# A change to a kernel

A Trainium2 kernel in raw Bass. Each change is traced through the code before it is run; then its result is given, and at the end why.

## The inputs

From the reference program:

~~~python
kernel_name = 'mk_macaron_d1_jaxref_r8_326379'
_drawn_inputs = setup_inputs
def setup_inputs(seed: int=0):
    np.random.seed(seed)
    _w = jnp.asarray
    def _L0_attn_setup():
        import jax, jax.numpy as jnp
        import numpy as np
        H = 16
        G = 4
        MAX_POS = 128
        key = jax.random.key(seed)
        ks = jax.random.split(key, 6)
        B, T, D = (8, 128, 128)
        hd = D // H
        s = 0.02
        return {'x': jax.random.normal(ks[0], (B, T, D), jnp.float32), 'Wq': jax.random.normal(ks[1], (D, D), jnp.float32) * s, 'Wk': jax.random.normal(ks[2], (hd * G, D), jnp.float32) * s, 'Wv': jax.random.normal(ks[3], (hd * G, D), jnp.float32) * s, 'Wo': jax.random.normal(ks[4], (D, D), jnp.float32) * s, 'E': jax.random.normal(ks[5], (2 * MAX_POS - 1, hd), jnp.float32) * s}
    _L0_attn_in = _L0_attn_setup()
    def _L0_ffn_setup():
        import jax, jax.numpy as jnp
        import numpy as np
        D_MODEL = 128
        M = 64
        INNER = 16
        key = jax.random.key(seed)
        ks = jax.random.split(key, 9)
        def init(k, shape, fan_in):
            bound = 1.0 / np.sqrt(fan_in)
            return jax.random.uniform(k, shape, jnp.float32, -bound, bound)
        x = jax.random.normal(ks[0], (16, 512, D_MODEL), dtype=jnp.float32)
        Win = init(ks[1], (D_MODEL, M), D_MODEL)
        bin_ = init(ks[2], (M,), D_MODEL)
        W1 = init(ks[3], (M, INNER), 1)
        b1 = init(ks[4], (M, INNER), 1)
        W2 = init(ks[5], (M, INNER), INNER)
        b2 = init(ks[6], (M,), INNER)
        Wout = init(ks[7], (M, D_MODEL), M)
        bout = init(ks[8], (D_MODEL,), M)
        return {'x': x, 'Win': Win, 'bin_': bin_, 'W1': W1, 'b1': b1, 'W2': W2, 'b2': b2, 'Wout': Wout, 'bout': bout}
    _L0_ffn_in = _L0_ffn_setup()
    _d = {'L0_attn_x': _L0_attn_in['x'], 'L0_attn_Wq': _L0_attn_in['Wq'], 'L0_attn_Wk': _L0_attn_in['Wk'], 'L0_attn_Wv': _L0_attn_in['Wv'], 'L0_attn_Wo': _L0_attn_in['Wo'], 'L0_attn_E': _L0_attn_in['E'], 'L0_ffn_Win': _L0_ffn_in['Win'], 'L0_ffn_bin_': _L0_ffn_in['bin_'], 'L0_ffn_W1': _L0_ffn_in['W1'], 'L0_ffn_b1': _L0_ffn_in['b1'], 'L0_ffn_W2': _L0_ffn_in['W2'], 'L0_ffn_b2': _L0_ffn_in['b2'], 'L0_ffn_Wout': _L0_ffn_in['Wout'], 'L0_ffn_bout': _L0_ffn_in['bout']}
    _x0 = _d['L0_attn_x']
    _d['L0_attn_x'] = jax.random.normal(jax.random.fold_in(jax.random.key(seed), 1), (2, 1024, 128), dtype=_x0.dtype)
    del _x0
    return _d
def setup_inputs(seed=0):
    import zlib
    import numpy as np
    out = dict(_drawn_inputs(seed))
    spreads = {}
    factors = {'L0_attn_Wq': 8.0,
     'L0_attn_Wk': 8.0,
     'L0_attn_Wv': 8.0,
     'L0_attn_Wo': 8.0,
     'L0_attn_E': 8.0,
     'L0_ffn_bin_': 8.0}
    for name, (base, spread) in spreads.items():
        noise = np.random.default_rng([zlib.crc32(name.encode()), seed]).standard_normal(out[name].shape)
        drawn = base * np.exp(spread * noise) if base else spread * noise
        out[name] = jnp.asarray(drawn.astype(out[name].dtype))
    for name, factor in factors.items():
        out[name] = (out[name] * factor).astype(out[name].dtype)
    return out
~~~

## The kernel

This version passes the check below. Parts that the changes do not touch are left out, as marked.

~~~python
from contextlib import ExitStack
import concourse.bass as bass
from concourse import mybir
F32 = mybir.dt.float32
BF16 = mybir.dt.bfloat16
ALU = mybir.AluOpType
ACT = mybir.ActivationFunctionType
AX_X = mybir.AxisListType.X
P = 128
B, T, D = 2, 1024, 128
H, G, HD = 16, 4, 8
REACH = 127
NE = 2 * REACH + 1
M, INNER = 64, 16
EPS = 1e-5
NT = B * T // P
QT = T // P
UNITS = B * H // 2
SETS = 4
BANK = 512
# ... lines 21 to 31 stand in the diff
SLOTS = UNITS * QT
BODY = SETS * QT
LOOP_FROM = QT
LOOPS = (SLOTS - Q_LEAD - LOOP_FROM) // BODY
# ... lines 36 to 52 left out
def slot_no(at, times=1, plus=0):
    return at[0] * (BODY * times) + (at[1] * times + plus)
def unit_no(at, times=1, plus=0):
    return at[0] * (SETS * times) + (at[1] // QT * times + plus)
def key_tile(at):
# ... lines 58 to 76 stand in the diff
        ident = sb("ident", [P, P], F32)
# ... lines 78 to 102 stand in the diff
        k_set = sb("k_set", [P, SETS, 2, T], BF16)
        v_set = sb("v_set", [P, SETS, QT, 32], F32)
        qe_stage = sb("qe_stage", [P, 2, QT, QEW], F32)
# ... lines 106 to 117 left out
        def part(cols, dt=F32):
            words = cols if dt == F32 else cols // 2
# ... lines 120 to 156 stand in the diff
        var_ready = sem("var_ready")
        rstd_ready = sem("rstd_ready")
# ... lines 159 to 162 left out
        x_biased_ready = sem("x_biased_ready")
        s_in_psum = sem("s_in_psum")
# ... lines 165 to 175 stand in the diff
        k_in_psum = sem("k_in_psum")
        v_in_psum = sem("v_in_psum")
# ... lines 178 to 189 stand in the diff
        bias_loaded = [sem(f"bias_loaded{h}") for h in range(2)]
        q_last_ready = sem("q_last_ready")
# ... lines 192 to 200 left out
        st_ready = sem("st_ready")
# ... lines 202 to 211 left out
        x2_ready = sem("x2_ready")
        out_stored = sem("out_stored")
        pool_passed = sem("pool_passed")
# ... lines 215 to 278 stand in the diff
                v = ap[bass.ds(u, 1)]
                if len(v.shape) == 3:
                    return v.rearrange("o a b -> (o a) b")
                return v.rearrange("o a b c -> (o a) b c")
            def store_and_skew(u, s, h):
                sp.wait_ge(qe_staged, 8 * u + 4 * h + 4)
                hold(sp, sp_passed)
                wait(sp, bias_loaded[h], 16 * u)
                hold(sp, sp_passed)
                z = 2 * s + h
                dst = qe_dram[z, P:P + T * QEW].rearrange("(t p w) -> p t w", p=P, w=QEW)
                sp.dma_start(dst, qe_stage[:, h, :, :]).then_inc(qe_stored[h], 16)
                sp.wait_ge(qe_stored[h], 16 * u + 16)
                hold(sp, sp_passed)
                wait(sp, st_ready, 4 * QT * (u - SETS + 1))
                hold(sp, sp_passed)
                src = bass.AP(qe_dram.tensor, z * SLOT + P - 1, [[QEW - 1, P], [P * QEW, QT], [1, WIN]])
                sp.dma_start(bias[:, s, h, :, :], src).then_inc(bias_loaded[h], 16)
            def max_rows(u, s):
                sp.wait_ge(max_step, 5 * u + 5)
                hold(sp, sp_passed)
                for h in range(2):
                    for i in range(3):
                        row = HB * h + KS + i
# ... lines 303 to 323 stand in the diff
            sp.wait_ge(out_stored, 64)
        @block.gpsimd
        def _(pool):
            pool.memset(ident[:], 0.0).then_inc(ident_zero, 1)
            pool.wait_ge(ident_zero, 1)
            pool.affine_select(out=ident[:], in_=ident[:], compare_op=ALU.not_equal, fill=1.0, base=0,
# ... lines 330 to 370 stand in the diff
                hold(pool, pool_passed)
                pool.tensor_copy(q_last[:, h, :], qe_stage[:, h, :, NE - 1:NE].rearrange("p t o -> p (t o)")
                                 ).then_inc(q_last_ready, 1)
            def fix(u, s, h):
# ... lines 375 to 382 left out
                last = q_last[:, h, :].rearrange("p (t o) -> p t o", o=1).broadcast_to([P, QT, P])
# ... lines 384 to 388 left out
            def step(i, j, static):
                if within(static, 2, UNITS):
                    keep_last(i + 2, 1)
                    fix(i + 2, (j + 2) % SETS, 1)
                if within(static, 3, UNITS):
                    keep_last(i + 3, 0)
                    fix(i + 3, (j + 3) % SETS, 0)
            for i in range(-3, 1):
                step(i, i % SETS, i)
            with pool.Fori(0, LOOPS) as turn:
                for j in range(SETS):
# ... lines 400 to 411 stand in the diff
                for c in (0, 2):
                    act.wait_ge(xnt_in_psum, 4 * f + c + 1)
# ... lines 414 to 437 stand in the diff
                wait(act, qe_stored[h], unit_no(at, 16))
                wait(act, q_last_ready, unit_no(at, 2, h - 1))
                act.copy(qe_stage[:, h, 2 * pair:2 * pair + 2, :].rearrange("p t w -> p (t w)"),
                         ps[:, MISC, :]).then_inc(qe_staged, 1)
            def slot(at, static):
                if within(static, 0):
                    for t in range(4):
                        act.wait_ge(st_ready, slot_no(at, 4, t + 1))
# ... lines 446 to 452 left out
            for c in (0, 2):
                act.wait_ge(at_in_psum, c + 1)
                act.copy(xn_t[:, c * BANK:(c + 1) * BANK], ps[:, c, :]).then_inc(at_by_act, 1)
            xn_t_copy(2)
            ffn(1)
# ... lines 458 to 477 stand in the diff
                    dve.bn_aggr(mean_var[:, t, :], stats[:, t, :]).then_inc(mean_ready, 1)
                dve.wait_ge(mean_ready, NT * (f + 1))
                dve.tensor_scalar(var_eps, mean_var[:, :, 1:2].rearrange("p t o -> p (t o)"), EPS, None,
                                  ALU.add).then_inc(var_ready, 1)
                dve.wait_ge(rstd_ready, f + 1)
                for t in range(NT):
                    dve.tensor_scalar(xn[:, t, :], src[:, t, :], mean_var[:, t, 0:1], rstd[:, t:t + 1],
                                      ALU.subtract, ALU.mult).then_inc(xn_ready, 1)
                for c in (1, 3):
                    dve.wait_ge(xnt_in_psum, 4 * f + c + 1)
# ... lines 488 to 509 stand in the diff
                    dve.scalar_tensor_tensor(out=dst[:, 4 * c:4 * c + 4, :].rearrange("p t d -> p (t d)"),
# ... lines 511 to 527 stand in the diff
                dve.tensor_copy(q_split[:, 0, cols], q32[:, cols]).then_inc(q_split_step, 1)
                dve.wait_ge(q_split_step, 5 * b + 1)
                dve.tensor_tensor(q_rest[:, cols], q32[:, cols], q_split[:, 0, cols],
                                  ALU.subtract).then_inc(q_split_step, 1)
                dve.wait_ge(q_split_step, 5 * b + 2)
                dve.tensor_copy(q_split[:, 1, cols], q_rest[:, cols]).then_inc(q_split_step, 1)
                dve.wait_ge(q_split_step, 5 * b + 3)
                dve.tensor_tensor(q32[:, cols], q_rest[:, cols], q_split[:, 1, cols],
                                  ALU.subtract).then_inc(q_split_step, 1)
                dve.wait_ge(q_split_step, 5 * b + 4)
# ... lines 538 to 596 left out
            def slot(at, static):
                if key_tile(at) == 1 and within(static, -QT):
                    copy_out(ahead(at, -QT))
                s_at = ahead(at, S_LEAD)
# ... lines 601 to 611 left out
            for c in (1, 3):
                dve.wait_ge(at_in_psum, c + 1)
                dve.tensor_copy(xn_t[:, c * BANK:(c + 1) * BANK], ps[:, c, :]).then_inc(at_by_dve, 1)
            for c in range(4):
# ... lines 616 to 622 stand in the diff
        def _(pe):
            def transposes(f):
                for c in range(4):
                    for t in range(4 * c, 4 * c + 4):
                        pe.wait_ge(xn_ready, NT * f + t + 1)
                        last = pe.transpose(ps[:, c, P * (t % 4):P * (t % 4) + P], xn[:, t, :], ident[:])
                    last.then_inc(xnt_in_psum, 1)
                pe.wait_ge(xnt_by_act, 2 * f + 2)
                pe.wait_ge(xnt_by_dve, 2 * f + 2)
            def ffn(f):
# ... lines 633 to 652 stand in the diff
                                     g_t[rows, P * (t % QT):P * (t % QT) + P], wout[rows, :], start=True, stop=True)
                    if t % 4 == 3:
# ... lines 655 to 682 stand in the diff
                    last = pe.matmul(ps[:, MISC, QEW * i:QEW * i + QEW], q_set[:, s, h, P * qt:P * qt + P],
                                     e_rows[:], start=True, stop=True)
                last.then_inc(qe_in_psum, 1)
            def scores(at, which):
# ... lines 687 to 693 left out
                while i < QT:
# ... lines 695 to 699 left out
                    last = pe.matmul(ps[:, S_BANK + 2 * which + i // 4, P * (i % 4):P * (i % 4 + n)],
# ... lines 701 to 745 left out
            def slot(at, static):
                kt = key_tile(at)
                s_at = ahead(at, S_LEAD)
# ... lines 749 to 757 left out
                if kt == 1 and within(static, -QT):
                    misc_free(at, static)
# ... lines 760 to 766 stand in the diff
                if within(static, -1):
                    weigh(ahead(at, -1))
                if within(static, 0):
# ... lines 770 to 779 left out
            pe.wait_ge(attn_ready, 2 * UNITS + 2)
            for c in range(4):
                for t in range(4 * c, 4 * c + 4):
                    b, qt = t // QT, t % QT
                    last = pe.transpose(ps[:, c, P * (t % 4):P * (t % 4) + P],
                                        attn[:, b, qt, :], ident[:])
                last.then_inc(at_in_psum, 1)
# ... lines 787 to 793 stand in the diff
            transposes(2)
            ffn(1)
def kernel(L0_attn_x, L0_attn_Wq, L0_attn_Wk, L0_attn_Wv, L0_attn_Wo, L0_attn_E, L0_ffn_Win, L0_ffn_bin_,
           L0_ffn_W1, L0_ffn_b1, L0_ffn_W2, L0_ffn_b2, L0_ffn_Wout, L0_ffn_bout):
    import numpy as np
    import concourse.bacc as bacc
# ... lines 800 to 820 stand in the diff
    feeds, args = {}, []
    for name, a in arrays.items():
        a = np.ascontiguousarray(a)
# ... lines 824 to 829 left out
~~~

## The check

Each version is built for the chip and then run in the instruction-level simulator with its race detector on. The run must end, and the outputs must be finite and agree with the reference within bounds. A version can fail by a data race, a semaphore race, a deadlock, NaN or inf, wrong values, a read of memory that it has not written, or a refusal by the build. The simulator fills memory that was never written with NaN and refuses most reads of bytes that still belong to an earlier tile.

## Change 1, to the kernel above

~~~diff
--- before.py
+++ after.py
@@ -21,11 +21,16 @@
 WIN = 3 * P
 QEW = 256
 SLOT = P + T * QEW + P
-Q_PART = (0, 0, 1, 0, 2, 1)
-K_PART = (0, 1, 0, 2, 0, 1)
+Q_PART = (0, 0, 0, 1, 1, 2)
+K_PART = (0, 1, 2, 0, 1, 0)
 KS = HD * len(Q_PART)
 KM = KS + 3
+QD = 3 * HD + 3
 HB = 64
+PE_UNITS, ACT_UNITS = 8, 4
+OWN_UNITS = INNER - PE_UNITS - ACT_UNITS
+ACT_ORDER = (0, 8, 1, 2, 9, 3, 4, 10, 5, 6, 11, 7)
+assert sorted(ACT_ORDER) == list(range(PE_UNITS + ACT_UNITS)) and OWN_UNITS == ACT_UNITS
 S_LEAD = 12
 M_LEAD = S_LEAD - 8
 Q_LEAD = 20
@@ -58,19 +63,18 @@
     return at[1] % QT
 def set_of(at):
     return at[1] // QT % SETS
-def loads_of(at):
-    return at[0] * 80 + 80 * (at[1] // BODY + 1)
+def loads_of(at, loads):
+    return at[0] * (16 * loads) + 16 * loads * (at[1] // BODY + 1)
 def within(static, lead, count=SLOTS):
     return static is None or 0 <= static + lead < count
-def macaron_attention(nc, x, Wq_t, Wk_t, Wv_t, Wo_t, E_t, k_shift, Win, b_in, W1, b1, W2, b2,
-                      Wout, b_out, out):
+def macaron_attention(nc, x, w_rows, w_channels, E_t, e_masks, k_shift, b_out, out):
     with ExitStack() as ctx:
         def sb(name, shape, dt):
             return ctx.enter_context(nc.sbuf_tensor(name, shape, dt))
         def sem(name):
             return ctx.enter_context(nc.semaphore(name))
-        q_rows = nc.dram_tensor("q_rows", [UNITS, 2, KM, T], BF16, kind="Internal").ap()
-        k_rows = nc.dram_tensor("k_rows", [B * G, KS, 2, T], BF16, kind="Internal").ap()
+        q_parts = nc.dram_tensor("q_parts", [2 * UNITS, QD, T], BF16, kind="Internal").ap()
+        k_parts = nc.dram_tensor("k_parts", [B, 2 * G, 3 * HD, T], BF16, kind="Internal").ap()
         qe_dram = nc.dram_tensor("qe_dram", [SETS * 2, SLOT], F32, kind="Internal").ap()
         ps = ctx.enter_context(nc.psum_tensor("ps", [P, 8, BANK], F32))
         MISC, OUT_BANK, T_BANK, S_BANK = 0, 1, 2, 4
@@ -78,25 +82,19 @@
         x1 = sb("x1", [P, NT, D], F32)
         attn = sb("attn", [P, B, QT, D], F32)
         v_all = sb("v_all", [P, B, G, QT, 32], F32)
-        wq = sb("wq", [P, D], F32)
-        wk = sb("wk", [P, 2, G * HD], F32)
-        wv = sb("wv", [P, G * HD], F32)
-        wo = sb("wo", [P, D], F32)
+        w_row = sb("w_row", [P, M + D + 3 * G * HD + D], F32)
+        at_q, at_k, at_v, at_o = M, M + D, M + D + 2 * G * HD, M + D + 3 * G * HD
+        win, wq, wk = w_row[:, 0:M], w_row[:, at_q:at_k], w_row[:, at_k:at_v]
+        wv, wo = w_row[:, at_v:at_o], w_row[:, at_o:at_o + D]
+        w_chan = sb("w_chan", [P, 3 * INNER + 2 + D], F32)
+        bin_c, w1_c, b1_c = w_chan[:, 0:1], w_chan[:, 1:1 + INNER], w_chan[:, 1 + INNER:1 + 2 * INNER]
+        w2_c = w_chan[:, 1 + 2 * INNER:1 + 3 * INNER]
+        b2_c, wout = w_chan[:, 1 + 3 * INNER:2 + 3 * INNER], w_chan[:, 2 + 3 * INNER:]
         kshift = sb("kshift", [2 * G * HD, 1], F32)
-        win = sb("win", [P, M], F32)
-        bin_c = sb("bin_c", [P, 1], F32)
-        w1_c = sb("w1_c", [P, INNER], F32)
-        b1_c = sb("b1_c", [P, INNER], F32)
-        w2_c = sb("w2_c", [P, INNER], F32)
-        b2_c = sb("b2_c", [P, 1], F32)
-        wout = sb("wout", [P, D], F32)
         bout = sb("bout", [P, D], F32)
         minus_half = sb("minus_half", [P, NT], F32)
         zeros = sb("zeros", [2 * SETS, P], F32)
-        e_rev = sb("e_rev", [HD, QEW], F32)
-        e_rel = sb("e_rel", [HD, QEW], F32)
-        e_rest = sb("e_rest", [HD, 2, QEW], F32)
-        e_part = sb("e_part", [HD, 3, QEW], BF16)
+        e_mask = sb("e_mask", [P, 3], F32)
         e_rows = sb("e_rows", [P, QEW], BF16)
         bias = sb("bias", [P, SETS, 2, QT, WIN], F32)
         q_set = sb("q_set", [P, SETS, 2, T], BF16)
@@ -120,37 +118,47 @@
             v = room[:, used[0]:used[0] + words]
             used[0] += words
             return v if dt == F32 else v.bitcast(dt)
+        w2_diag = part(PE_UNITS * P).rearrange("p (j n) -> p j n", j=PE_UNITS)
         x_in = part(NT * D).rearrange("p (t d) -> p t d", t=NT)
         xn = part(NT * D).rearrange("p (t d) -> p t d", t=NT)
         xn_t = part(NT * D)
         x_biased = part(NT * D).rearrange("p (t d) -> p t d", t=NT)
         s_t = part(T)
-        h_pre = part(T)
         hidden = part(4 * T).rearrange("p (j t) -> p j t", j=4)
-        g_t = part(T)
         stats = part(NT * 6).rearrange("p (t s) -> p t s", t=NT)
         mean_var = part(NT * 2).rearrange("p (t s) -> p t s", t=NT)
         var_eps = part(NT)
         rstd = part(NT)
-        w2_diag = part(INNER * P).rearrange("p (j n) -> p j n", j=INNER)
         hidden_flat = hidden.rearrange("p j t -> p (j t)")
         q_rest = x_in.rearrange("p t d -> p (t d)")
         k_rest = hidden_flat[0:2 * G * HD, 0:NT * D]
         q32 = hidden_flat[:, NT * D:2 * NT * D]
         k32 = x_biased.rearrange("p t d -> p (t d)")[0:2 * G * HD, :]
         q_split = part(3 * NT * D, BF16).rearrange("p (s t) -> p s t", s=3)
-        k_split = part(3 * NT * D, BF16)[0:2 * G * HD, :].rearrange("p (s t) -> p s t", s=3)
+        k_split_full = part(3 * NT * D, BF16)
+        k_split = k_split_full[0:2 * G * HD, :].rearrange("p (s t) -> p s t", s=3)
+        q_split_words = q_split.rearrange("p s t -> p (s t)").bitcast(F32)
+        hidden_dve = q_split_words[:, 0:2 * T].rearrange("p (j t) -> p j t", j=2)
+        hidden_own = q_split_words[:, 2 * T:3 * T]
+        k_split_words = k_split_full.bitcast(F32)
+        h_pre, g_sum, g_t = (k_split_words[:, T * i:T * i + T] for i in range(3))
+        e_rev, e_rel, e_rest, e_low = part(QEW), part(QEW), part(QEW), part(QEW)
+        e_part = part(3 * QEW, BF16).rearrange("p (s w) -> p s w", s=3)
         assert used[0] <= SETS * 2 * QT * WIN
-        x_loaded = sem("x_loaded")
-        weights_loaded = sem("weights_loaded")
+        x_loaded = [sem(f"x_loaded{c}") for c in range(2)]
+        rows_loaded = sem("rows_loaded")
+        channels_loaded = sem("channels_loaded")
+        e_loaded = sem("e_loaded")
         bout_loaded = sem("bout_loaded")
         ident_zero = sem("ident_zero")
         ident_ready = sem("ident_ready")
         consts_ready = sem("consts_ready")
+        q_cleared = sem("q_cleared")
+        k_ones = sem("k_ones")
         diag_ready = sem("diag_ready")
         bout_halved = sem("bout_halved")
         e_step = sem("e_step")
-        e_placed = sem("e_placed")
+        e_ready = sem("e_ready")
         pads_written = sem("pads_written")
         stats_ready = sem("stats_ready")
         mean_ready = sem("mean_ready")
@@ -165,11 +173,11 @@
         s_by_act = sem("s_by_act")
         s_by_dve = sem("s_by_dve")
         h_by_act = sem("h_by_act")
-        h_pre_ready = sem("h_pre_ready")
-        h_by_dve = sem("h_by_dve")
         h_used = sem("h_used")
-        g_by_act = sem("g_by_act")
-        g_by_dve = sem("g_by_dve")
+        h_for_dve = sem("h_for_dve")
+        own_step = sem("own_step")
+        g_step = sem("g_step")
+        g_ready = sem("g_ready")
         y_in_psum = sem("y_in_psum")
         x_new = sem("x_new")
         q_in_psum = sem("q_in_psum")
@@ -178,12 +186,14 @@
         q_scaled = sem("q_scaled")
         k_shifted = sem("k_shifted")
         q_split_step = sem("q_split_step")
-        k_split_step = sem("k_split_step")
+        k_split_by_act = sem("k_split_by_act")
+        k_split_by_pool = sem("k_split_by_pool")
         v_cleared = sem("v_cleared")
         v_ready = sem("v_ready")
         q_stored = sem("q_stored")
         k_stored = sem("k_stored")
-        unit_loaded = [sem(f"unit_loaded{s}") for s in range(SETS)]
+        q_loaded = [sem(f"q_loaded{s}") for s in range(SETS)]
+        kv_loaded = [sem(f"kv_loaded{s}") for s in range(SETS)]
         qe_in_psum = sem("qe_in_psum")
         qe_staged = sem("qe_staged")
         qe_stored = [sem(f"qe_stored{h}") for h in range(2)]
@@ -215,64 +225,60 @@
         sp_passed = sem("sp_passed")
         x_dram = x.rearrange("(t p) d -> p t d", p=P)
         out_dram = out.rearrange("(t p) d -> p t d", p=P)
-        WEIGHTS = 20
+        Q_LOADS, KV_LOADS = 6, 7
         block = ctx.enter_context(nc.Block())
         def near_tiles(qt):
             return [kt for kt in (qt - 1, qt, qt + 1) if 0 <= kt < QT]
         @block.sync
         def _(sp):
             for c in range(2):
-                sp.dma_start(x_in[:, 8 * c:8 * c + 8, :], x_dram[:, 8 * c:8 * c + 8, :]).then_inc(x_loaded, 16)
-            for dst, src in ((win[:], Win), (wq[:], Wq_t), (wk[:, 0, :], Wk_t), (wk[:, 1, :], Wk_t),
-                             (wv[:], Wv_t), (wo[:], Wo_t), (kshift[:], k_shift), (e_rev[:, 0:NE], E_t)):
-                sp.dma_start(dst, src).then_inc(weights_loaded, 16)
-            for h in range(B):
-                rows = slice(M * h, M * h + M)
-                for dst, src in ((bin_c, b_in), (w1_c, W1), (b1_c, b1), (w2_c, W2), (b2_c, b2), (wout, Wout)):
-                    sp.dma_start(dst[rows, :], src).then_inc(weights_loaded, 16)
-            sp.dma_start(bout[:], b_out.partition_broadcast(P)).then_inc(bout_loaded, 16)
-            sp.wait_ge(consts_ready, 5)
+                sp.dma_start(x_in[:, 8 * c:8 * c + 8, :], x_dram[:, 8 * c:8 * c + 8, :]).then_inc(x_loaded[c], 16)
+            sp.wait_ge(consts_ready, 2)
             sp.dma_start(qe_dram[:, 0:P], zeros[:]).then_inc(pads_written, 16)
             sp.dma_start(qe_dram[:, SLOT - P:SLOT], zeros[:]).then_inc(pads_written, 16)
-            sp.dma_start(q_rows[:, :, KS:KM, :].rearrange("u h r t -> (u h) (r t)"),
+            sp.wait_ge(q_cleared, 1)
+            sp.dma_start(q_parts[:, 3 * HD:QD, :].rearrange("u r t -> u (r t)"),
                          q_set[0:2 * UNITS, :, :, :].rearrange("p s h t -> p (s h t)")[:, 0:3 * T]
                          ).then_inc(pads_written, 16)
-            sp.wait_ge(e_step, 6)
-            sp.wait_ge(consts_ready, 5)
-            for base in (0, HB):
-                for r, k in enumerate(K_PART):
-                    sp.dma_start(e_rows[base + HD * r:base + HD * r + HD, :], e_part[:, k, :]).then_inc(e_placed, 16)
-            for b in range(B):
-                for r in range(len(Q_PART)):
-                    for v in range(2):
-                        if v == 0 and r == 0:
-                            sp.wait_ge(k_split_step, 5 * b + 5)
-                        sp.dma_start(k_rows[b * G:(b + 1) * G, HD * r:HD * r + HD, v, :],
-                                     k_split[v * G * HD:(v + 1) * G * HD, K_PART[r], b * T:(b + 1) * T]
-                                     ).then_inc(k_stored, 16)
-                for r in range(len(Q_PART)):
-                    if r == 0:
-                        sp.wait_ge(q_split_step, 5 * b + 5)
-                    dst = q_rows[b * QT:(b + 1) * QT, :, HD * r:HD * r + HD, :].rearrange("u h d t -> (u h) d t")
-                    sp.dma_start(dst, q_split[:, Q_PART[r], b * T:(b + 1) * T]).then_inc(q_stored, 16)
-            sp.wait_ge(k_stored, 16 * 2 * B * len(K_PART))
-            sp.wait_ge(q_stored, 16 * B * len(Q_PART))
-            sp.wait_ge(pads_written, 48)
-            sp.wait_ge(v_ready, NT)
-            def load_unit(u, s, k):
+            def store_q(b):
+                sp.wait_ge(q_split_step, 5 * b + 5)
+                for i in range(3):
+                    dst = q_parts[b * H:(b + 1) * H, HD * i:HD * i + HD, :]
+                    sp.dma_start(dst, q_split[:, i, b * T:(b + 1) * T]).then_inc(q_stored, 16)
+            def store_k(b):
+                sp.wait_ge(k_split_by_act, 3 * b + 3)
+                for i in range(3):
+                    dst = k_parts[b, :, HD * i:HD * i + HD, :]
+                    sp.dma_start(dst, k_split[:, i, b * T:(b + 1) * T]).then_inc(k_stored, 16)
+            def load_q(u, s):
                 wait(sp, pv_done, QT * (u - SETS) + QT)
                 hold(sp, sp_passed)
-                uk = u // 2 if isinstance(u, int) else k
                 for h in range(2):
-                    rows = slice(HB * h, HB * h + KS)
-                    sp.dma_start(q_set[HB * h:HB * h + KM, s, h, :], one(q_rows[:, h], u)).then_inc(unit_loaded[s], 16)
-                    sp.dma_start(k_set[rows, s, :, :], one(k_rows, uk)).then_inc(unit_loaded[s], 16)
+                    for i, r in enumerate((0, 3, 5)):
+                        times = Q_PART.count(i)
+                        end = QD if i == 2 else HD * i + HD
+                        src = one(q_parts.rearrange("(u h) r t -> u h r t", h=2)[:, h, HD * i:end, :], u)
+                        rows = HB * h + HD * r
+                        if times > 1:
+                            src = src.rearrange("(o d) t -> o d t", o=1).broadcast_to([times, HD, T])
+                        sp.dma_start(q_set[rows:rows + times * (end - HD * i), s, h, :], src).then_inc(q_loaded[s], 16)
+            def load_kv(uk, s):
+                for h in range(2):
+                    for r, n in ((0, 3), (3, 2), (5, 1)):
+                        b, g = (uk // G, uk % G)
+                        if isinstance(uk, int):
+                            src = k_parts[b].rearrange("(v g) r t -> g r v t", g=G)[g, 0:HD * n]
+                        else:
+                            src = k_parts[bass.ds(b, 1)].rearrange("o (v g) r t -> (o g) r v t", g=G)
+                            src = src[bass.ds(g, 1), 0:HD * n].rearrange("o r v t -> (o r) v t")
+                        rows = HB * h + HD * r
+                        sp.dma_start(k_set[rows:rows + HD * n, s, :, :], src).then_inc(kv_loaded[s], 16)
                 v_by_unit = v_all[:].rearrange("p b g k c -> p (b g) (k c)")
                 src = v_by_unit[:, uk, :] if isinstance(uk, int) else v_by_unit[:, bass.ds(uk, 1), :]
                 dst = v_set[:, s, :, :].rearrange("p k c -> p (k c)")
                 if not isinstance(uk, int):
                     dst = v_set[:, s:s + 1, :, :].rearrange("p s k c -> p s (k c)")
-                sp.dma_start(dst, src).then_inc(unit_loaded[s], 16)
+                sp.dma_start(dst, src).then_inc(kv_loaded[s], 16)
             def one(ap, u):
                 if isinstance(u, int):
                     return ap[u]
@@ -303,21 +309,39 @@
                         sp.dma_start(q_set[row:row + 1, s, h, :],
                                      neg_part[QT * h:QT * h + QT, i, :]).then_inc(max_rows_placed, 16)
             def step(i, j, static, uk):
-                if within(static, 3, UNITS):
-                    load_unit(i + 3, (j + 3) % SETS, uk)
+                if within(static, 3, UNITS) and static != -2:
+                    load_q(i + 3, (j + 3) % SETS)
+                    load_kv(uk, (j + 3) % SETS)
                 if within(static, 2, UNITS):
                     store_and_skew(i + 2, (j + 2) % SETS, 1)
                 if within(static, 1, UNITS):
                     max_rows(i + 1, (j + 1) % SETS)
                 if within(static, 3, UNITS):
                     store_and_skew(i + 3, (j + 3) % SETS, 0)
-            for i in range(-3, 1):
-                step(i, i % SETS, i, None)
+            sp.wait_ge(k_ones, 1)
+            store_q(0)
+            sp.wait_ge(q_stored, 48)
+            sp.wait_ge(pads_written, 48)
+            load_q(0, 0)
+            store_k(0)
+            sp.wait_ge(k_stored, 48)
+            sp.wait_ge(v_ready, NT)
+            load_kv(0, 0)
+            store_and_skew(0, 0, 0)
+            load_q(1, 1)
+            load_kv(0, 1)
+            store_q(1)
+            store_k(1)
+            step(-2, -2 % SETS, -2, None)
+            for i in range(-1, 1):
+                step(i, i % SETS, i, (i + 3) // 2)
+            sp.wait_ge(q_stored, 96)
+            sp.wait_ge(k_stored, 96)
             with sp.Fori(0, LOOPS) as turn:
                 for j in range(SETS):
                     step(turn * SETS + (1 + j), (1 + j) % SETS, None, turn * 2 + (2 + j // 2))
             for i in range(1 + LOOPS * SETS, UNITS):
-                step(i, i % SETS, i, None)
+                step(i, i % SETS, i, (i + 3) // 2)
             for c in range(4):
                 sp.wait_ge(x_new, 4 + c + 1)
                 sp.dma_start(out_dram[:, 4 * c:4 * c + 4, :], xn[:, 4 * c:4 * c + 4, :]).then_inc(out_stored, 16)
@@ -330,41 +354,34 @@
                                pattern=[[-1, P]], channel_multiplier=1).then_inc(ident_ready, 1)
             pool.memset(minus_half[:], -0.5).then_inc(consts_ready, 1)
             pool.memset(zeros[:], 0.0).then_inc(consts_ready, 1)
-            pool.memset(e_rows[:], 0.0).then_inc(consts_ready, 1)
-            pool.memset(k_set[:], 1.0).then_inc(consts_ready, 1)
-            pool.memset(q_set[:], 0.0).then_inc(consts_ready, 1)
+            def rstd_of(f):
+                pool.wait_ge(var_ready, f + 1)
+                pool.tensor_tensor(rstd, var_eps, minus_half[:], ALU.pow).then_inc(rstd_ready, 1)
+            def diagonals():
+                for j in range(PE_UNITS):
+                    pool.tensor_scalar(w2_diag[:, j, :], ident[:], w2_c[:, j:j + 1], None, ALU.mult).then_inc(diag_ready, 1)
+            def x_biased_of(src):
+                bout_all = bout[:].rearrange("p (o d) -> p o d", o=1).broadcast_to([P, NT, D])
+                pool.tensor_tensor(x_biased, src, bout_all, ALU.add).then_inc(x_biased_ready, 1)
+            rstd_of(0)
+            pool.wait_ge(channels_loaded, 16)
+            pool.wait_ge(ident_ready, 1)
+            diagonals()
+            pool.wait_ge(bout_loaded, 16)
+            pool.tensor_scalar(bout[:], bout[:], 0.5, None, ALU.mult).then_inc(bout_halved, 1)
+            pool.wait_ge(bout_halved, 1)
+            x_biased_of(x_in)
             pool.memset(v_all[:], 0.0).then_inc(v_cleared, 1)
             pool.wait_ge(v_cleared, 1)
             pool.memset(v_all[:, :, :, :, HD:HD + 1], 1.0).then_inc(v_cleared, 1)
-            pool.wait_ge(bout_loaded, 16)
-            pool.tensor_scalar(bout[:], bout[:], 0.5, None, ALU.mult).then_inc(bout_halved, 1)
-            pool.wait_ge(bout_halved, 1)
-            pool.wait_ge(x_loaded, 32)
-            bout_all = bout[:].rearrange("p (o d) -> p o d", o=1).broadcast_to([P, NT, D])
-            def rstd_of(f):
-                pool.wait_ge(var_ready, f + 1)
-                pool.tensor_tensor(rstd, var_eps, minus_half[:], ALU.pow).then_inc(rstd_ready, 1)
-            pool.tensor_tensor(x_biased, x_in, bout_all, ALU.add).then_inc(x_biased_ready, 1)
-            rstd_of(0)
-            pool.wait_ge(weights_loaded, 16 * WEIGHTS)
-            pool.wait_ge(ident_ready, 1)
-            for j in range(INNER):
-                pool.tensor_scalar(w2_diag[:, j, :], ident[:], w2_c[:, j:j + 1], None, ALU.mult).then_inc(diag_ready, 1)
+            pool.memset(k_set[:], 1.0).then_inc(k_ones, 1)
             rstd_of(1)
             for b in range(B):
                 cols = slice(b * T, (b + 1) * T)
-                kr = k_rest[:, cols]
-                kk = k32[:, cols]
-                pool.wait_ge(k_shifted, b + 1)
-                pool.tensor_copy(k_split[:, 0, cols], kk).then_inc(k_split_step, 1)
-                pool.wait_ge(k_split_step, 5 * b + 1)
-                pool.tensor_tensor(kr, kk, k_split[:, 0, cols], ALU.subtract).then_inc(k_split_step, 1)
-                pool.wait_ge(k_split_step, 5 * b + 2)
-                pool.tensor_copy(k_split[:, 1, cols], kr).then_inc(k_split_step, 1)
-                pool.wait_ge(k_split_step, 5 * b + 3)
-                pool.tensor_tensor(kk, kr, k_split[:, 1, cols], ALU.subtract).then_inc(k_split_step, 1)
-                pool.wait_ge(k_split_step, 5 * b + 4)
-                pool.tensor_copy(k_split[:, 2, cols], kk).then_inc(k_split_step, 1)
+                for i, (dst, src) in enumerate(((k_rest, k32), (k32, k_rest))):
+                    pool.wait_ge(k_split_by_act, 3 * b + i + 1)
+                    pool.tensor_tensor(dst[:, cols], src[:, cols], k_split[:, i, cols],
+                                       ALU.subtract).then_inc(k_split_by_pool, 1)
             def keep_last(u, h):
                 pool.wait_ge(qe_staged, 8 * u + 4 * h + 4)
                 wait(pool, bias_fixing, 2 * (2 * (u - 1) + h + 1))
@@ -400,12 +417,10 @@
                     step(turn * SETS + (1 + j), (1 + j) % SETS, None)
             for i in range(1 + LOOPS * SETS, UNITS):
                 step(i, i % SETS, i)
-            pool.wait_ge(st_ready, 4 * SLOTS)
-            for j in range(INNER):
-                pool.tensor_scalar(w2_diag[:, j, :], ident[:], w2_c[:, j:j + 1], None, ALU.mult).then_inc(diag_ready, 1)
-            pool.wait_ge(x2_ready, 4)
-            pool.tensor_tensor(x_biased, x1[:], bout_all, ALU.add).then_inc(x_biased_ready, 1)
+            pool.wait_ge(st_ready, 4 * QT * (UNITS - SETS + 1))
+            diagonals()
             rstd_of(2)
+            x_biased_of(x1[:])
         @block.scalar
         def _(act):
             def xn_t_copy(f):
@@ -414,24 +429,47 @@
                     act.copy(xn_t[:, c * BANK:(c + 1) * BANK], ps[:, c, :]).then_inc(xnt_by_act, 1)
             def ffn(f):
                 act.wait_ge(s_in_psum, f + 1)
-                act.activation(s_t[:, 0:BANK], ps[:, 4, :], ACT.Identity, bias=bin_c[:, 0:1]).then_inc(s_by_act, 1)
+                act.activation(s_t[:, 0:BANK], ps[:, 4, :], ACT.Identity, bias=bin_c).then_inc(s_by_act, 1)
                 act.wait_ge(s_by_act, f + 1)
                 act.wait_ge(s_by_dve, f + 1)
-                for j in range(0, INNER, 2):
-                    n = INNER * f + j
-                    if n >= 4:
-                        act.wait_ge(h_used, n - 3)
-                    act.activation(hidden[:, j % 4, :], s_t, ACT.Relu, bias=b1_c[:, j:j + 1],
-                                   scale=w1_c[:, j:j + 1]).then_inc(h_by_act, 1)
-                act.wait_ge(h_used, INNER * (f + 1))
-                act.activation(g_t[:, 0:BANK], ps[:, 6, :], ACT.Identity, bias=b2_c[:, 0:1]).then_inc(g_by_act, 1)
-            act.wait_ge(weights_loaded, 16 * WEIGHTS)
+                for j in ACT_ORDER:
+                    if j < PE_UNITS:
+                        if PE_UNITS * f + j >= 4:
+                            act.wait_ge(h_used, PE_UNITS * f + j - 3)
+                        dst, done = hidden[:, j % 4, :], h_by_act
+                    else:
+                        n = ACT_UNITS * f + j - PE_UNITS
+                        if n >= 2:
+                            act.wait_ge(g_step, 2 * (n - 1))
+                        dst, done = hidden_dve[:, j % 2, :], h_for_dve
+                    act.activation(dst, s_t, ACT.Relu, bias=b1_c[:, j:j + 1], scale=w1_c[:, j:j + 1]).then_inc(done, 1)
+            act.dma_start(w_row[:], w_rows).then_inc(rows_loaded, 16)
+            act.dma_start(w_chan[:], w_channels).then_inc(channels_loaded, 16)
+            act.dma_start(bout[:], b_out.partition_broadcast(P)).then_inc(bout_loaded, 16)
+            act.dma_start(e_rev[:, 0:NE], E_t).then_inc(e_loaded, 16)
+            act.dma_start(e_mask[:], e_masks).then_inc(e_loaded, 16)
+            act.dma_start(kshift[:], k_shift).then_inc(e_loaded, 16)
+            act.wait_ge(channels_loaded, 16)
             xn_t_copy(0)
             ffn(0)
             xn_t_copy(1)
-            for c in range(4):
-                act.wait_ge(q_in_psum, c + 1)
-                act.mul(q32[:, c * BANK:(c + 1) * BANK], ps[:, c, :], (1.0 / HD) ** 0.5).then_inc(q_scaled, 1)
+            act.wait_ge(e_loaded, 48)
+            for b in range(B):
+                for c in (2 * b, 2 * b + 1):
+                    act.wait_ge(q_in_psum, c + 1)
+                    act.mul(q32[:, c * BANK:(c + 1) * BANK], ps[:, c, :], (1.0 / HD) ** 0.5).then_inc(q_scaled, 1)
+                for c in (2 * b, 2 * b + 1):
+                    act.wait_ge(k_in_psum, c + 1)
+                    act.activation(k32[:, c * BANK:(c + 1) * BANK], ps[0:2 * G * HD, 4 + c, :], ACT.Identity,
+                                   bias=kshift[:, 0:1]).then_inc(k_shifted, 1)
+            for b in range(B):
+                cols = slice(b * T, (b + 1) * T)
+                for i, src in enumerate((k32, k_rest, k32)):
+                    if i == 0:
+                        act.wait_ge(k_shifted, 2 * b + 2)
+                    else:
+                        act.wait_ge(k_split_by_pool, 2 * b + i)
+                    act.copy(k_split[:, i, cols], src[:, cols]).then_inc(k_split_by_act, 1)
             def stage_qe(at):
                 h, pair = key_tile(at) // 4, key_tile(at) % 4
                 act.wait_ge(qe_in_psum, slot_no(at, 1, 1))
@@ -458,20 +496,15 @@
         @block.vector
         def _(dve):
             dve.memset(o_recip[:], 1.0).then_inc(attn_ready, 2)
-            dve.wait_ge(weights_loaded, 16 * WEIGHTS)
-            dve.tensor_copy(e_rev[:, NE:QEW], e_rev[:, NE - 1:NE]).then_inc(e_step, 1)
-            dve.wait_ge(e_step, 1)
-            dve.tensor_scalar(e_rel[:], e_rev[:], e_rev[:, 0:1], None, ALU.subtract).then_inc(e_step, 1)
-            dve.wait_ge(e_step, 2)
-            dve.tensor_copy(e_part[:, 0, :], e_rel[:]).then_inc(e_step, 1)
-            dve.wait_ge(e_step, 3)
-            dve.tensor_tensor(e_rest[:, 0, :], e_rel[:], e_part[:, 0, :], ALU.subtract).then_inc(e_step, 1)
-            dve.wait_ge(e_step, 4)
-            dve.tensor_copy(e_part[:, 1, :], e_rest[:, 0, :]).then_inc(e_step, 1)
-            dve.wait_ge(e_step, 5)
-            dve.tensor_tensor(e_part[:, 2, :], e_rest[:, 0, :], e_part[:, 1, :], ALU.subtract).then_inc(e_step, 1)
+            dve.memset(q_set[:], 0.0).then_inc(q_cleared, 1)
             def layer_norm(f, src):
                 for t in range(NT):
+                    if f == 0 and t % QT == 0:
+                        dve.wait_ge(x_loaded[t // QT], 16)
+                    if f == 1 and t % 4 == 0:
+                        dve.wait_ge(x_new, t // 4 + 1)
+                    if f == 2 and t % 4 == 0:
+                        dve.wait_ge(x2_ready, t // 4 + 1)
                     dve.bn_stats(stats[:, t, :], src[:, t, :]).then_inc(stats_ready, 1)
                 for t in range(NT):
                     dve.wait_ge(stats_ready, NT * f + t + 1)
@@ -488,22 +521,36 @@
                     dve.tensor_copy(xn_t[:, c * BANK:(c + 1) * BANK], ps[:, c, :]).then_inc(xnt_by_dve, 1)
             def ffn(f, dst):
                 dve.wait_ge(s_in_psum, f + 1)
-                dve.tensor_scalar(s_t[:, BANK:T], ps[:, 5, :], bin_c[:, 0:1], None, ALU.add).then_inc(s_by_dve, 1)
+                dve.tensor_scalar(s_t[:, BANK:T], ps[:, 5, :], bin_c, None, ALU.add).then_inc(s_by_dve, 1)
                 dve.wait_ge(s_by_act, f + 1)
                 dve.wait_ge(s_by_dve, f + 1)
-                for j in range(1, INNER, 2):
-                    n = INNER * f + j
-                    odd = n // 2
-                    if odd:
-                        dve.wait_ge(h_by_dve, odd)
+                for i in range(OWN_UNITS):
+                    j, n = PE_UNITS + ACT_UNITS + i, OWN_UNITS * f + i
+                    if n:
+                        dve.wait_ge(own_step, 2 * n)
                     dve.tensor_scalar(h_pre, s_t, w1_c[:, j:j + 1], b1_c[:, j:j + 1], ALU.mult,
-                                      ALU.add).then_inc(h_pre_ready, 1)
-                    dve.wait_ge(h_pre_ready, odd + 1)
-                    if n >= 4:
-                        dve.wait_ge(h_used, n - 3)
-                    dve.tensor_scalar(hidden[:, j % 4, :], h_pre, 0.0, None, ALU.max).then_inc(h_by_dve, 1)
-                dve.wait_ge(h_used, INNER * (f + 1))
-                dve.tensor_scalar(g_t[:, BANK:T], ps[:, 7, :], b2_c[:, 0:1], None, ALU.add).then_inc(g_by_dve, 1)
+                                      ALU.add).then_inc(own_step, 1)
+                    dve.wait_ge(own_step, 2 * n + 1)
+                    if n:
+                        dve.wait_ge(g_step, 2 * n)
+                    dve.tensor_scalar(hidden_own, h_pre, 0.0, None, ALU.max).then_inc(own_step, 1)
+                    dve.wait_ge(own_step, 2 * n + 2)
+                    if i == 0:
+                        dve.tensor_scalar(g_sum, hidden_own, w2_c[:, j:j + 1], None, ALU.mult).then_inc(g_step, 1)
+                    else:
+                        dve.scalar_tensor_tensor(out=g_sum, in0=hidden_own, scalar=w2_c[:, j:j + 1], in1=g_sum,
+                                                 op0=ALU.mult, op1=ALU.add).then_inc(g_step, 1)
+                    j = PE_UNITS + i
+                    dve.wait_ge(h_for_dve, n + 1)
+                    dve.wait_ge(g_step, 2 * n + 1)
+                    dve.scalar_tensor_tensor(out=g_sum, in0=hidden_dve[:, j % 2, :], scalar=w2_c[:, j:j + 1], in1=g_sum,
+                                             op0=ALU.mult, op1=ALU.add).then_inc(g_step, 1)
+                dve.wait_ge(h_used, PE_UNITS * (f + 1))
+                dve.wait_ge(g_step, 2 * OWN_UNITS * (f + 1))
+                for c in range(2):
+                    cols = slice(c * BANK, (c + 1) * BANK)
+                    dve.scalar_tensor_tensor(out=g_t[:, cols], in0=ps[:, 6 + c, :], scalar=b2_c, in1=g_sum[:, cols],
+                                             op0=ALU.add, op1=ALU.add).then_inc(g_ready, 1)
                 dve.wait_ge(x_biased_ready, f + 1)
                 for c in range(4):
                     dve.wait_ge(y_in_psum, 4 * f + c + 1)
@@ -511,17 +558,28 @@
                                              in0=ps[:, c, :], scalar=0.5,
                                              in1=x_biased[:, 4 * c:4 * c + 4, :].rearrange("p t d -> p (t d)"),
                                              op0=ALU.mult, op1=ALU.add).then_inc(x_new, 1)
-            dve.wait_ge(x_loaded, 32)
             layer_norm(0, x_in)
+            dve.wait_ge(channels_loaded, 16)
             ffn(0, x1)
-            dve.wait_ge(x_new, 4)
             layer_norm(1, x1)
-            for b in range(B):
-                for c in (2 * b, 2 * b + 1):
-                    dve.wait_ge(k_in_psum, c + 1)
-                    last = dve.tensor_scalar(k32[:, c * BANK:(c + 1) * BANK], ps[0:2 * G * HD, 4 + c, :],
-                                             kshift[:, 0:1], None, ALU.add)
-                last.then_inc(k_shifted, 1)
+            dve.wait_ge(e_loaded, 48)
+            dve.tensor_copy(e_rev[:, NE:QEW], e_rev[:, NE - 1:NE]).then_inc(e_step, 1)
+            dve.wait_ge(e_step, 1)
+            dve.tensor_scalar(e_rel, e_rev, e_rev[:, 0:1], None, ALU.subtract).then_inc(e_step, 1)
+            dve.wait_ge(e_step, 2)
+            dve.tensor_copy(e_part[:, 0, :], e_rel).then_inc(e_step, 1)
+            dve.wait_ge(e_step, 3)
+            dve.tensor_tensor(e_rest, e_rel, e_part[:, 0, :], ALU.subtract).then_inc(e_step, 1)
+            dve.wait_ge(e_step, 4)
+            dve.tensor_copy(e_part[:, 1, :], e_rest).then_inc(e_step, 1)
+            dve.wait_ge(e_step, 5)
+            dve.tensor_tensor(e_part[:, 2, :], e_rest, e_part[:, 1, :], ALU.subtract).then_inc(e_step, 1)
+            dve.wait_ge(e_step, 6)
+            dve.tensor_scalar(e_rows[:], e_part[:, 0, :], e_mask[:, 0:1], None, ALU.mult).then_inc(e_ready, 1)
+            for i in (1, 2):
+                dve.wait_ge(e_ready, i)
+                dve.scalar_tensor_tensor(out=e_rows[:], in0=e_part[:, i, :], scalar=e_mask[:, i:i + 1], in1=e_rows[:],
+                                         op0=ALU.mult, op1=ALU.add).then_inc(e_ready, 1)
             for b in range(B):
                 cols = slice(b * T, (b + 1) * T)
                 dve.wait_ge(q_scaled, 2 * b + 2)
@@ -616,7 +674,6 @@
                 dve.wait_ge(proj_in_psum, c + 1)
                 cols = x1[:, 4 * c:4 * c + 4, :].rearrange("p t d -> p (t d)")
                 dve.tensor_tensor(cols, ps[:, 4 + c, :], cols, ALU.add).then_inc(x2_ready, 1)
-            dve.wait_ge(x2_ready, 4)
             layer_norm(2, x1[:])
             ffn(1, xn)
         @block.tensor
@@ -633,20 +690,16 @@
                 for b in range(B):
                     for c in range(2):
                         cols = slice(b * T + c * BANK, b * T + (c + 1) * BANK)
-                        last = pe.matmul(ps[M * b:M * b + M, 4 + c, :], win[:], xn_t[:, cols], start=True, stop=True)
+                        last = pe.matmul(ps[M * b:M * b + M, 4 + c, :], win, xn_t[:, cols], start=True, stop=True)
                 last.then_inc(s_in_psum, 1)
-                pe.wait_ge(diag_ready, INNER * (f + 1))
-                for j in range(INNER):
-                    if j % 2 == 0:
-                        pe.wait_ge(h_by_act, INNER // 2 * f + j // 2 + 1)
-                    else:
-                        pe.wait_ge(h_by_dve, INNER // 2 * f + j // 2 + 1)
+                pe.wait_ge(diag_ready, PE_UNITS * (f + 1))
+                for j in range(PE_UNITS):
+                    pe.wait_ge(h_by_act, PE_UNITS * f + j + 1)
                     for c in range(2):
                         last = pe.matmul(ps[:, 6 + c, :], w2_diag[:, j, :], hidden[:, j % 4, c * BANK:(c + 1) * BANK],
-                                         start=(j == 0), stop=(j == INNER - 1))
+                                         start=(j == 0), stop=(j == PE_UNITS - 1))
                     last.then_inc(h_used, 1)
-                pe.wait_ge(g_by_act, f + 1)
-                pe.wait_ge(g_by_dve, f + 1)
+                pe.wait_ge(g_ready, 2 * f + 2)
                 for t in range(NT):
                     rows = slice(M * (t // QT), M * (t // QT) + M)
                     last = pe.matmul(ps[:, t // 4, P * (t % 4):P * (t % 4) + P],
@@ -655,28 +708,28 @@
                         last.then_inc(y_in_psum, 1)
             pe.wait_ge(ident_ready, 1)
             transposes(0)
-            pe.wait_ge(weights_loaded, 16 * WEIGHTS)
+            pe.wait_ge(rows_loaded, 16)
+            pe.wait_ge(channels_loaded, 16)
             ffn(0)
             pe.wait_ge(x_new, 4)
             transposes(1)
             for c in range(4):
                 cols = slice(c * BANK, (c + 1) * BANK)
-                pe.matmul(ps[:, c, :], wq[:], xn_t[:, cols], start=True, stop=True).then_inc(q_in_psum, 1)
-                pe.matmul(ps[0:2 * G * HD, 4 + c, :], wk[:].rearrange("p v c -> p (v c)"), xn_t[:, cols],
+                pe.matmul(ps[:, c, :], wq, xn_t[:, cols], start=True, stop=True).then_inc(q_in_psum, 1)
+                pe.matmul(ps[0:2 * G * HD, 4 + c, :], wk, xn_t[:, cols],
                           start=True, stop=True).then_inc(k_in_psum, 1)
             pe.wait_ge(q_scaled, 1)
             for t in range(NT):
-                last = pe.matmul(ps[:, MISC, 32 * t:32 * t + 32], xn_t[:, P * t:P * t + P], wv[:], start=True, stop=True)
+                last = pe.matmul(ps[:, MISC, 32 * t:32 * t + 32], xn_t[:, P * t:P * t + P], wv, start=True, stop=True)
             last.then_inc(v_in_psum, 1)
             pe.wait_ge(q_scaled, 4)
-            pe.wait_ge(k_shifted, 2)
+            pe.wait_ge(k_shifted, 4)
             pe.wait_ge(v_ready, NT)
-            pe.wait_ge(e_placed, 16 * 2 * len(K_PART))
-            pe.wait_ge(consts_ready, 5)
+            pe.wait_ge(e_ready, 3)
             def qe(at):
                 s, h, pair = set_of(at), key_tile(at) // 4, key_tile(at) % 4
                 if key_tile(at) == 0:
-                    pe.wait_ge(unit_loaded[s], loads_of(at))
+                    pe.wait_ge(q_loaded[s], loads_of(at, Q_LOADS))
                 wait(pe, qe_staged, slot_no(at))
                 for i in range(2):
                     qt = 2 * pair + i
@@ -760,7 +813,7 @@
                     outputs_to_rows(ahead(at, -QT))
                 if within(static, S_LEAD):
                     if key_tile(s_at) == 0:
-                        pe.wait_ge(unit_loaded[set_of(s_at)], loads_of(s_at))
+                        pe.wait_ge(kv_loaded[set_of(s_at)], loads_of(s_at, KV_LOADS))
                     scores(s_at, 0)
                 if within(static, 0):
                     exponents(at, 2)
@@ -787,7 +840,7 @@
             pe.wait_ge(at_by_act, 2)
             pe.wait_ge(at_by_dve, 2)
             for t in range(NT):
-                last = pe.matmul(ps[:, 4 + t // 4, P * (t % 4):P * (t % 4) + P], xn_t[:, P * t:P * t + P], wo[:],
+                last = pe.matmul(ps[:, 4 + t // 4, P * (t % 4):P * (t % 4) + P], xn_t[:, P * t:P * t + P], wo,
                                  start=True, stop=True)
                 if t % 4 == 3:
                     last.then_inc(proj_in_psum, 1)
@@ -800,21 +853,21 @@
     from concourse import mybir as my
     from concourse.bass_utils import run_bass_kernel_spmd
     E = np.asarray(L0_attn_E)
+    win, wq, wk, wv, wo = (np.asarray(L0_ffn_Win), np.asarray(L0_attn_Wq).T, np.asarray(L0_attn_Wk).T,
+                           np.asarray(L0_attn_Wv).T, np.asarray(L0_attn_Wo).T)
+    channels = np.concatenate([np.asarray(L0_ffn_bin_)[:, None], L0_ffn_W1, L0_ffn_b1, L0_ffn_W2,
+                               np.asarray(L0_ffn_b2)[:, None], L0_ffn_Wout], axis=1)
+    masks = np.zeros((P, 3), np.float32)
+    for base in (0, HB):
+        for r, k in enumerate(K_PART):
+            masks[base + HD * r:base + HD * r + HD, k] = 1.0
     arrays = {
         "x": np.asarray(L0_attn_x).reshape(B * T, D),
-        "Wq_t": np.asarray(L0_attn_Wq).T,
-        "Wk_t": np.asarray(L0_attn_Wk).T,
-        "Wv_t": np.asarray(L0_attn_Wv).T,
-        "Wo_t": np.asarray(L0_attn_Wo).T,
-        "E_t": E[::-1].T,
+        "w_rows": np.concatenate([win, wq, wk, wk, wv, wo], axis=1),
+        "w_channels": np.concatenate([channels, channels], axis=0),
+        "E_t": np.tile(E[::-1].T, (P // HD, 1)),
+        "e_masks": masks,
         "k_shift": np.concatenate([np.tile(E[NE - 1], G), np.tile(E[0], G)])[:, None],
-        "Win": L0_ffn_Win,
-        "b_in": np.asarray(L0_ffn_bin_)[:, None],
-        "W1": L0_ffn_W1,
-        "b1": L0_ffn_b1,
-        "W2": L0_ffn_W2,
-        "b2": np.asarray(L0_ffn_b2)[:, None],
-        "Wout": L0_ffn_Wout,
         "b_out": L0_ffn_bout,
     }
     nc = bacc.Bacc("TRN2", target_bir_lowering=False, num_devices=1)
~~~

### Trace

1. Hunks in order.
- Constants: `Q_PART`, `K_PART` reordered; `QD`=27; 16 hidden units split 8 to PE, 4 to ACT for DVE, 4 on DVE.
- DRAM scratch: `q_parts` [32,27,T], `k_parts` [2,8,24,T].
- Weights packed into `w_row`, `w_chan`; `e_mask` added.
- Staging: `w2_diag` moved to the front; `hidden_dve`, `hidden_own` lie over `q_split`; `h_pre`, `g_sum`, `g_t` over `k_split`; e buffers staged.
- Semaphores split or renamed.
- SP: batch 1 stored later, loads split into q and kv.
- Pool: memsets reordered, `rstd_of(0)` moved up, k subtractions only, second `diagonals()` earlier.
- ACT: weight DMAs, k shift, k split copies, FFN units.
- DVE: `q_set` clear, FFN sum, e parts, finer waits.
- PE: new wait names; host arrays packed.

2. Parts and pairs. The old pairs are (0,0),(0,1),(1,0),(0,2),(2,0),(1,1); the new are (0,0),(0,1),(0,2),(1,0),(1,1),(2,0), the same set. `load_q` fills rows 0-23 (part 0 three times), 24-39 (part 1 twice) and 40-50 (part 2 and three zero rows), ending at KM=51. `load_kv` puts parts 0,1,2 at 0-23, 0,1 at 24-39 and 0 at 40-47, as `K_PART` says. There are 2·3=6 q loads and 2·3+1=7 kv loads, as `Q_LOADS, KV_LOADS = 6, 7`.

3. Unit indices. SLOTS=128 and LOOPS=(128-20-8)//32=3. Static i=-1,0 load units 2,3 with uk=1. In the loop, turn 0 j=0 loads unit 4 with `turn * 2 + (2 + j // 2)`=2; turn 1 j=2 loads unit 10 with uk=5; turn 2 j=3 loads unit 15 with uk=7. Static 13-15 load nothing. Units 0 and 1 are loaded by hand, and `static != -2` avoids repeating unit 1. Correct.

4. FFN. ACT order 0,8,1,2,9,3,4...: unit 4 needs `h_used` 1, unit 10 needs `g_step` 2, which needs only unit 8. The last PE unit, 7, needs `h_used` 4. No cycle appears. `hidden_dve` slot n reuses n-2 after `g_step` 2(n-1), exactly its reader's increment. DVE adds PSUM banks 6 and 7 after `h_used` 8(f+1), with only one PSUM tensor input per instruction. PE reads `g_t` after `g_ready` 2f+2.

5. k split. ACT copies part 0, Pool subtracts after `3 * b + i + 1`, and ACT resumes at `2 * b + i`. Batch 0 counts by_act 1,2,3 and by_pool 1,2; batch 1 ends at 6 and 4. `k32` overlays `x_biased`, whose reader ends before `pe.wait_ge(x_new, 4)`, which precedes the k matmuls. Ordered.

6. e rows. e loads are waited with `e_loaded, 48`; three exclusive masks select one part each, every in-place add waits `e_ready`, and rows with no mask become 0. PE waits `e_ready, 3`. Packed widths are 64+128+96+128=416 and 1+16+16+16+1+128=178, matching both tiles.

7. Pool's new order. The lines run `pool.memset(minus_half[:], -0.5).then_inc(consts_ready, 1)`, `pool.memset(zeros[:], 0.0)`, then `rstd_of(0)`: `pool.wait_ge(var_ready, f + 1)` and a `tensor_tensor` reading `minus_half[:]`. What orders that read behind the memset? Pool has no wait on `consts_ready`. `var_ready` comes from DVE, which up to there has waited only on `x_loaded`, `stats_ready` and `mean_ready`; the x DMAs leave SP before its `consts_ready` wait. No chain leads back to the Pool memset.

8. Did the old order cover it? Pool waited `v_cleared, 1` and `bout_halved, 1`, both raised by Pool instructions after the memset, before `rstd_of(0)`. Those waits now follow it. The rest of this program waits on such same-engine dependences: `ident_zero` before `affine_select`, `v_cleared` before the ones, `bout_halved` before the add. The Trainium skill's GPSIMD page says consecutive Pool instructions are no barrier between cores, the stated danger being partitions another core wrote. Here each core reads its own partitions, so silicon may well be right; a detector that demands a semaphore for a read after write would still report the pair.

9. Staging under `bias`. The line naming `room` is left out, but `assert used[0] <= SETS * 2 * QT * WIN` fits a flat overlay of `bias`. Offsets in words: `w2_diag` 0, `x_in` 1024, `xn` 3072, `xn_t` 5120, `x_biased` 7168, `s_t` 9216, `hidden` 10240, `q_split` 14496, `k_split` 17568, e buffers 20640, end 22048 of 24576. Each (set, half) of `bias` is 3072 words.

10. First skew, set 0 half 0, covers 0-3071, including `q_rest`. Its `qe_staged` wait needs PE, which waits `v_ready, NT`. The v evacuation lines are left out, but the printed DVE lines up to the last `q_rest` subtraction have no v copy before them, and ACT and Pool hold none, so `v_ready` 16 follows that read. Set 1 half 0 covers `k32`; `store_k(1)` has waited `k_split_by_act` 6 first. Both close.

11. Set 2 half 0 covers 12288-15359. `store_q(1)` reads part 0 of batch 1 at words 15008-15519, by DMA counting `q_stored`. In step(-1) `store_and_skew(2, 2, 0)` writes through 15359. `sp.wait_ge(q_stored, 96)` stands only after step(0). Is the source read finished by then? Waits in between concern `qe_staged`, `qe_stored`, `bias_loaded` and the like; none is the completion of `store_q(1)`. The same happens to k: step(0) writes set 2 half 1 (15360-18431) and set 3 half 0 (18432-21503) over batch-1 `k_split` words before `k_stored, 96`.

12. Does the shared SP queue order them? The DMA page says nothing orders DMAs across the 16 engines and that the completion semaphore is the ordering available. Within one engine's queue, a later descriptor's completion does show earlier reads finished, and `qe_stored` of a later DMA is awaited; a detector treating a queue as FIFO could accept this. Under the semaphore rule it is an unordered overwrite.

13. Tail. `pool.wait_ge(st_ready, 4 * QT * (UNITS - SETS + 1))`=416 covers units 0-12; `w2_diag` lies in set 0, last used by unit 12, and the bound equals the skew's for u=16. `x_biased_of(x1[:])` follows `var_ready` 3, after every `x2_ready` wait. Closed.

14. Weighing. Arithmetic, indices and FFN counts hold; no deadlock appears. The unordered `minus_half` read is met first, on every schedule. The staging overwrite follows later and depends on queue ordering. Both are unordered accesses to SBUF, so a data race is forecast; a detector lenient towards in-order engines and queues would let the version through.

Verdict before the run: it fails with a data race (chance of passing: 27 in 100).

### Result

The version failed with a data race.

~~~text
RaceCondition: Single-core race (core 0)
READ(minus_half) without proper synchronization with prior op WRITE(minus_half) which is Pool instruction #8, but this READ is only synchronized with Pool instructions through #5.
Prior Instruction I-674 :  PL Memset out=[dt.float32@minus_half_set:[[16, 128], [1, 16]]] mode=Const constant=3204448256  update:S[consts_ready]++1
Current Instruction I-677 :  PL TensorTensor wait:S[var_ready]>=1 out=[dt.float32@bias_set+14480:[[24576, 128], [1, 16]]] in=[dt.float32@bias_set+14464:[[24576, 128], [1, 16]], dt.float32@minus_half_set:[[16, 128], [1, 16]]] op=AluOpType.pow  update:S[rstd_ready]++1
~~~

## Trying a fix

Step 7 found it: I-677 reads `minus_half`, while Pool's known progress ends at #5, short of I-674's memset, #8. `consts_ready` must reach 2 before `rstd_of(0)`. Step 11's missing order is also mended: the 96-count store waits must precede the overwriting skews.

~~~diff
--- before.py
+++ after.py
@@ -334,8 +334,8 @@
             store_k(1)
             step(-2, -2 % SETS, -2, None)
+            sp.wait_ge(q_stored, 96)
+            sp.wait_ge(k_stored, 96)
             for i in range(-1, 1):
                 step(i, i % SETS, i, (i + 3) // 2)
-            sp.wait_ge(q_stored, 96)
-            sp.wait_ge(k_stored, 96)
             with sp.Fori(0, LOOPS) as turn:
                 for j in range(SETS):
@@ -364,4 +364,5 @@
                 bout_all = bout[:].rearrange("p (o d) -> p o d", o=1).broadcast_to([P, NT, D])
                 pool.tensor_tensor(x_biased, src, bout_all, ALU.add).then_inc(x_biased_ready, 1)
+            pool.wait_ge(consts_ready, 2)
             rstd_of(0)
             pool.wait_ge(channels_loaded, 16)
~~~

The count 2 takes in both Pool memsets, so every later read of `minus_half` follows its write. Both 96 counts come from six stores already issued when SP waits, so the move adds no cycle; step(-2) skews only below word 9216, clear of both split buffers. The remaining risk is a second race that the first one hid, perhaps on the shared staging or in left-out lines. A pass is more likely than not. Chance of passing: 77 in 100.

The patched version passed the check.

The run confirms that the patched version passes; it was not run on a chip. The `consts_ready` wait cures the reported fault and keeps the early `rstd_of(0)`. The moved waits are more order than needed: "missing order" and "must precede" are false, since ring order already puts the skews' writes behind the stores' reads.

## Why change 1 failed

The deciding rule: a Pool read of an earlier Pool write needs a wait that covers the write, or an explicit drain, between them even on one engine. In the passing kernel `pool.wait_ge(v_cleared, 1)` and `pool.wait_ge(bout_halved, 1)` stood before `rstd_of(0)`; that they covered the memset is likely, as no message says so.

On a chip: both operands cover 128 partitions from the same start, so each Q7 core reads only what it wrote. Harm is unclear; not run.

The trace in hindsight. The trace's forecast was right: step 7 decided it, and step 8 named the waits that used to stand in front. Step 11 omits that "set 2 half 1 (15360-18431)" also overlaps batch-1 q words.

Step 12's "it is an unordered overwrite" and step 14's "Both are unordered accesses to SBUF" are false of the staging. Each `store_and_skew` waits for its own later store, which by its 128-partition shape uses all 16 engines. Within one ring a later packet's write comes after an earlier packet's read, so the full `qe_stored` count shows that the batch-1 stores have read their source.

Step 9 rested on the left-out `room` line; the message's `bias_set+14480` supports the overlay. Step 10 leaned on unprinted v lines.

To carry over. When an engine's work is moved earlier past waits, list which earlier writes, its own included, those waits also covered, and check that each moved read still has a semaphore path from its writer or an explicit drain between them.
